# A change to a kernel

A Trainium2 kernel in Tile. Each change is traced through the code before it is run; then its result is given, and at the end why.

## The inputs

From the reference program:

~~~python
kernel_name = 'mk_pixart_seq_d1_seqx_r4_8f379d'
~~~

The reference program's inputs, by name, type and shape:

~~~text
x: float32 [8, 512, 256]
cond_1024: float32 [8, 256]
ctx_1024: float32 [8, 64, 256]
L0_xcond_ln_gamma: float32 [256]
L0_xcond_ln_beta: float32 [256]
L0_xcond_Wq: float32 [256, 256]
L0_xcond_Wk: float32 [256, 256]
L0_xcond_Wv: float32 [256, 256]
L0_xcond_router_W: float32 [768, 3]
L0_xcond_router_b: float32 [3]
L0_xcond_e_w1: float32 [3, 768, 512]
L0_xcond_e_b1: float32 [3, 512]
L0_xcond_e_w2: float32 [3, 512, 256]
L0_xcond_e_b2: float32 [3, 256]
L0_xcond_gate_w1: float32 [768, 256]
L0_xcond_gate_b1: float32 [256]
L0_xcond_gate_w2: float32 [256, 256]
L0_xcond_gate_b2: float32 [256]
L0_xcond_out_w: float32 [256, 256]
L0_xcond_out_b: float32 [256]
~~~

## The kernel

This version passes the check below.

~~~python
from contextlib import ExitStack
import concourse.bass as bass
import concourse.tile as tile
from concourse import mybir
from concourse.masks import make_identity
from concourse._compat import with_exitstack
F32 = mybir.dt.float32
AF = mybir.ActivationFunctionType
ALU = mybir.AluOpType
AX = mybir.AxisListType
PSUM = bass.MemoryType.PSUM
@with_exitstack
def kernel_body(
    ctx: ExitStack,
    tc: tile.TileContext,
    x: bass.AP,
    cond: bass.AP,
    context: bass.AP,
    ln_gamma: bass.AP,
    ln_beta: bass.AP,
    Wq: bass.AP,
    Wk: bass.AP,
    Wv: bass.AP,
    router_W: bass.AP,
    router_b: bass.AP,
    e_w1: bass.AP,
    e_b1: bass.AP,
    e_w2: bass.AP,
    e_b2: bass.AP,
    gate_w1: bass.AP,
    gate_b1: bass.AP,
    gate_w2: bass.AP,
    gate_b2: bass.AP,
    out_w: bass.AP,
    out_b: bass.AP,
    out: bass.AP,
):
    nc = tc.nc
    P = 128
    B, T, H = x.shape
    CT = context.shape[1]
    E, C3, RH = e_w1.shape
    KH = H // P
    NT = T // P
    RC = RH // P
    NE = E * RC
    NCH = NE + H // P
    G0 = E * RH
    R0 = G0 + H
    WC = R0 + E
    SC = CT + E
    LN_EPS = 1e-5
    SCALE = float(H) ** -0.5
    const = ctx.enter_context(tc.tile_pool(name="const", bufs=1))
    setup = ctx.enter_context(tc.tile_pool(name="setup", bufs=2))
    xpool = ctx.enter_context(tc.tile_pool(name="xpool", bufs=4))
    work = ctx.enter_context(tc.tile_pool(name="work", bufs=2))
    hpool = ctx.enter_context(tc.tile_pool(name="hpool", bufs=4))
    ps_h = ctx.enter_context(tc.tile_pool(name="ps_h", bufs=2, space=PSUM))
    ps_m = ctx.enter_context(tc.tile_pool(name="ps_m", bufs=2, space=PSUM))
    ps_o = ctx.enter_context(tc.tile_pool(name="ps_o", bufs=2, space=PSUM))
    def misc(name):
        return ps_m.tile([P, 512], F32, tag="m", name=name)
    x_sb = {}
    def load_x(b):
        x_sb[b] = xpool.tile([P, NT, H], F32, tag="x", name=f"x_{b}")
        nc.sync.dma_start(x_sb[b], x[b].rearrange("(t p) d -> p t d", p=P))
    def rows_of(w):
        return w.rearrange("(k p) n -> p k n", p=P)
    def weight(src, name, eng):
        t = const.tile([P, src.shape[0] // P, src.shape[1]], F32, tag=name, name=name)
        eng.dma_start(t, rows_of(src))
        return t
    ctx_sb = const.tile([P, B * CT // P, H], F32, tag="ctx_sb", name="ctx_sb")
    nc.sync.dma_start(ctx_sb, context.flatten_outer_dims().rearrange("(t p) d -> p t d", p=P))
    load_x(0)
    wv_sb = weight(Wv, "wv_sb", nc.scalar)
    wk_sb = weight(Wk, "wk_sb", nc.scalar)
    wq_sb = weight(Wq, "wq_sb", nc.scalar)
    NR = NE + 3 * KH + E * KH
    rows = const.tile([NR, P], F32, tag="rows", name="rows")
    r = 0
    for src, n in (
        (e_b1.rearrange("e (c p) -> (e c) p", p=P), NE),
        (gate_b1.rearrange("(c p) -> c p", p=P), KH),
        (ln_gamma.rearrange("(c p) -> c p", p=P), KH),
        (ln_beta.rearrange("(c p) -> c p", p=P), KH),
        (e_b2.rearrange("e (c p) -> (e c) p", p=P), E * KH),
    ):
        nc.sync.dma_start(rows[r : r + n, :], src)
        r += n
    cond_sb = const.tile([B, H], F32, tag="cond_sb", name="cond_sb")
    nc.sync.dma_start(cond_sb, cond)
    w1 = const.tile([P, 2 * KH, WC], F32, tag="w1", name="w1")
    for lo in (KH, 0):
        sl = slice(lo * P, (lo + KH) * P)
        for e in range(E):
            nc.gpsimd.dma_start(
                w1[:, lo : lo + KH, e * RH : (e + 1) * RH], rows_of(e_w1[e, sl, :])
            )
        nc.gpsimd.dma_start(w1[:, lo : lo + KH, G0:R0], rows_of(gate_w1[sl, :]))
        nc.gpsimd.dma_start(w1[:, lo : lo + KH, R0:WC], rows_of(router_W[sl, :]))
    anchor = slice(2 * H, 3 * H)
    rwc = const.tile([P, KH, E], F32, tag="rwc", name="rwc")
    nc.scalar.dma_start(rwc, rows_of(router_W[anchor, :]))
    def row_to_all(src, name):
        t = const.tile([P, src.shape[0]], F32, tag=name, name=name)
        nc.scalar.dma_start(t, src.partition_broadcast(P))
        return t
    rb_bc = row_to_all(router_b, "rb_bc")
    gb2_bc = row_to_all(gate_b2, "gb2_bc")
    ob_bc = row_to_all(out_b, "ob_bc")
    ow_sb = weight(out_w, "ow_sb", nc.scalar)
    gw2_sb = weight(gate_w2, "gw2_sb", nc.scalar)
    ident = const.tile([P, P], F32, tag="ident", name="ident")
    make_identity(nc, ident)
    eps_t = const.tile([P, 1], F32, tag="eps_t", name="eps_t")
    nc.vector.memset(eps_t, LN_EPS)
    cols = const.tile([P, NR], F32, tag="cols", name="cols")
    pt = misc("pt_rows")
    nc.tensor.transpose(pt[:, :NR], rows, ident[:NR, :NR])
    nc.vector.tensor_copy(cols, pt[:, :NR])
    b1_c = cols[:, :NCH]
    gamma_c = cols[:, NCH : NCH + KH]
    beta_c = cols[:, NCH + KH : NCH + 2 * KH]
    b2_c = cols[:, NCH + 2 * KH :]
    condT = const.tile([P, KH, B], F32, tag="condT", name="condT")
    pt = misc("pt_cond")
    for k in range(KH):
        nc.tensor.transpose(pt[:, k * B : (k + 1) * B], cond_sb[:, k * P : (k + 1) * P], ident[:B, :B])
    nc.vector.tensor_copy(condT.rearrange("p k b -> p (k b)"), pt[:, : KH * B])
    ctxT = const.tile([P, KH, B * CT], F32, tag="ctxT", name="ctxT")
    for k in range(KH):
        pt = misc(f"pt_ctx_{k}")
        for t in range(B * CT // P):
            nc.tensor.transpose(pt[:, t * P : (t + 1) * P], ctx_sb[:, t, k * P : (k + 1) * P], ident)
        nc.vector.tensor_copy(ctxT[:, k, :], pt)
    wqT = const.tile([P, KH, H], F32, tag="wqT", name="wqT")
    for k in range(KH):
        pt = misc(f"pt_wq_{k}")
        for i in range(KH):
            nc.tensor.transpose(pt[:, i * P : (i + 1) * P], wq_sb[:, i, k * P : (k + 1) * P], ident)
        nc.vector.tensor_copy(wqT[:, k, :], pt[:, :H])
    def project(w_sb, src, evacuate, name):
        for m in range(KH):
            ps = misc(f"ps_{name}_{m}")
            for k in range(KH):
                nc.tensor.matmul(
                    ps[:, : B * CT],
                    w_sb[:, k, m * P : (m + 1) * P],
                    src[:, k, :],
                    start=(k == 0),
                    stop=(k == KH - 1),
                )
            evacuate(m, ps[:, : B * CT])
    vT = const.tile([P, KH, B * CT], F32, tag="vT", name="vT")
    kT = const.tile([P, KH, B * CT], F32, tag="kT", name="kT")
    project(wv_sb, ctxT, lambda m, ps: nc.scalar.copy(vT[:, m, :], ps), "v")
    project(wk_sb, ctxT, lambda m, ps: nc.vector.tensor_copy(kT[:, m, :], ps), "k")
    mr = const.tile([P, KH, B, SC], F32, tag="mr", name="mr")
    def keep_m(m, ps):
        nc.vector.tensor_copy(mr[:, m, :, :CT], ps.rearrange("p (b c) -> p b c", c=CT))
        nc.gpsimd.tensor_copy(
            mr[:, m, :, CT:], w1[:, m, R0:WC].unsqueeze(1).to_broadcast([P, B, E])
        )
    project(wqT, kT, keep_m, "m")
    S = {}
    def normalize(b):
        xb = x_sb[b]
        st = work.tile([P, NT, nc.vector.BN_STATS_DIM], F32, tag="st", name=f"st_{b}")
        mv = work.tile([P, NT, nc.vector.BN_AGGR_DIM], F32, tag="mv", name=f"mv_{b}")
        for t in range(NT):
            nc.vector.bn_stats(st[:, t, :], xb[:, t, :])
            nc.vector.bn_aggr(mv[:, t, :], st[:, t, :])
        sd = work.tile([P, NT], F32, tag="sd", name=f"sd_{b}")
        nc.scalar.activation(sd, mv[:, :, 1], AF.Sqrt, bias=eps_t)
        rstd = work.tile([P, NT], F32, tag="rstd", name=f"rstd_{b}")
        nc.vector.reciprocal(rstd, sd)
        xn = work.tile([P, NT, H], F32, tag="xn", name=f"xn_{b}")
        for t in range(NT):
            nc.vector.tensor_scalar(
                xn[:, t, :], xb[:, t, :], mv[:, t, 0:1], rstd[:, t : t + 1], ALU.subtract, ALU.mult
            )
        S["xn", b] = xn
    def transpose_x(b):
        xn = S.pop(("xn", b))
        nxT = work.tile([P, KH, T], F32, tag="nxT", name=f"nxT_{b}")
        for k in range(KH):
            pt = misc(f"pt_x_{b}_{k}")
            for t in range(NT):
                nc.tensor.transpose(pt[:, t * P : (t + 1) * P], xn[:, t, k * P : (k + 1) * P], ident)
            nc.vector.tensor_scalar(
                nxT[:, k, :], pt, gamma_c[:, k : k + 1], beta_c[:, k : k + 1], ALU.mult, ALU.add
            )
        S["nxT", b] = nxT
    def scores(b):
        nxT = S["nxT", b]
        ps = misc(f"ps_s_{b}")[:, : NT * SC].rearrange("p (t c) -> p t c", c=SC)
        for t in range(NT):
            for k in range(KH):
                nc.tensor.matmul(
                    ps[:, t, :],
                    nxT[:, k, t * P : (t + 1) * P],
                    mr[:, k, b, :],
                    start=(k == 0),
                    stop=(k == KH - 1),
                )
        mx = work.tile([P, NT], F32, tag="mx", name=f"mx_{b}")
        nc.vector.tensor_reduce(mx, ps[:, :, :CT], AX.X, ALU.max)
        nmx = work.tile([P, NT], F32, tag="nmx", name=f"nmx_{b}")
        nc.vector.tensor_scalar_mul(nmx, mx, -SCALE)
        lg = work.tile([P, NT, E], F32, tag="lg", name=f"lg_{b}")
        nc.vector.tensor_tensor(
            lg, ps[:, :, CT:], rbias[:, b, :].unsqueeze(1).to_broadcast([P, NT, E]), ALU.add
        )
        w = work.tile([P, NT, CT], F32, tag="w", name=f"w_{b}")
        sm = work.tile([P, NT], F32, tag="sm", name=f"sm_{b}")
        for t in range(NT):
            nc.scalar.activation(
                w[:, t, :], ps[:, t, :CT], AF.Exp, bias=nmx[:, t : t + 1], scale=SCALE,
                accum_out=sm[:, t : t + 1],
            )
        rs = work.tile([P, NT], F32, tag="rs", name=f"rs_{b}")
        nc.vector.reciprocal(rs, sm)
        nc.vector.tensor_tensor(w, w, rs.unsqueeze(2).to_broadcast([P, NT, CT]), ALU.mult)
        S["w", b], S["lg", b] = w, lg
    def transpose_w(b):
        w = S.pop(("w", b))
        base = (b % 2) * CT
        wT = work.tile([P, T], F32, tag="wT", name=f"wT_{b}")
        pt = misc(f"pt_w_{b}")
        for j in range(NT // 2):
            nc.tensor.transpose(
                pt[:, j * P : (j + 1) * P], w[:, 2 * j : 2 * j + 2, :].rearrange("p t c -> p (t c)"), ident
            )
        for i in range(2):
            nc.vector.tensor_copy(
                wT[base : base + CT, :].rearrange("p (j i t) -> p i j t", i=2, t=P)[:, i],
                pt[i * CT : (i + 1) * CT, : NT // 2 * P].rearrange("p (j t) -> p j t", t=P),
            )
        S["wT", b] = wT
    def router(b):
        wT, vw, lg = S["wT", b], S["vw", b // 2], S.pop(("lg", b))
        base = (b % 2) * CT
        ps = misc(f"ps_r_{b}")[:, : NT * E].rearrange("p (t c) -> p t c", c=E)
        for t in range(NT):
            nc.tensor.matmul(
                ps[:, t, :],
                wT[base : base + CT, t * P : (t + 1) * P],
                vw[base : base + CT, R0:WC],
                start=True,
                stop=True,
            )
        nc.vector.tensor_tensor(lg, ps, lg, ALU.add)
        mx = work.tile([P, NT], F32, tag="rmx", name=f"rmx_{b}")
        nc.vector.tensor_reduce(mx, lg, AX.X, ALU.max)
        nc.vector.tensor_tensor(lg, lg, mx.unsqueeze(2).to_broadcast([P, NT, E]), ALU.subtract)
        ex = work.tile([P, NT, E], F32, tag="ex", name=f"ex_{b}")
        nc.scalar.activation(ex, lg, AF.Exp)
        sm = work.tile([P, NT], F32, tag="rsm", name=f"rsm_{b}")
        nc.vector.tensor_reduce(sm, ex, AX.X, ALU.add)
        rs = work.tile([P, NT], F32, tag="rrs", name=f"rrs_{b}")
        nc.vector.reciprocal(rs, sm)
        pr = work.tile([P, NT, E], F32, tag="pr", name=f"pr_{b}")
        nc.vector.tensor_tensor(pr, ex, rs.unsqueeze(2).to_broadcast([P, NT, E]), ALU.mult)
        S["pr", b] = pr
    def value_weights(j):
        vw = work.tile([P, WC], F32, tag="vw", name=f"vw_{j}")
        for n0 in range(0, WC, 512):
            n1 = min(n0 + 512, WC)
            ps = misc(f"ps_vw_{j}_{n0}")
            for k in range(KH):
                nc.tensor.matmul(
                    ps[:, : n1 - n0],
                    vT[:, k, j * 2 * CT : (j + 1) * 2 * CT],
                    w1[:, KH + k, n0:n1],
                    start=(k == 0),
                    stop=(k == KH - 1),
                )
            nc.vector.tensor_copy(vw[:, n0:n1], ps[:, : n1 - n0])
        S["vw", j] = vw
    abias = const.tile([P, NCH, B], F32, tag="abias", name="abias")
    rbias = const.tile([P, B, E], F32, tag="rbias", name="rbias")
    def anchor_router():
        ps = misc("ps_rb")
        for b in range(B):
            cb = setup.tile([P, KH, P], F32, tag="cb", name=f"cb_{b}")
            nc.gpsimd.tensor_copy(cb, condT[:, :, b : b + 1].to_broadcast([P, KH, P]))
            for k in range(KH):
                nc.tensor.matmul(
                    ps[:, b * E : (b + 1) * E], cb[:, k, :], rwc[:, k, :],
                    start=(k == 0), stop=(k == KH - 1),
                )
        nc.vector.tensor_tensor(
            rbias,
            ps[:, : B * E].rearrange("p (b e) -> p b e", e=E),
            rb_bc.unsqueeze(1).to_broadcast([P, B, E]),
            ALU.add,
        )
    def anchor_first_layer():
        ps = misc("ps_ab")
        for g in range(E + 1):
            src, n = (e_w1[g, anchor, :], RC) if g < E else (gate_w1[anchor, :], KH)
            wa = setup.tile([P, KH, RH], F32, tag="wa", name=f"wa_{g}")
            nc.gpsimd.dma_start(wa[:, :, : n * P], rows_of(src))
            for i in range(n):
                c = g * RC + i
                for k in range(KH):
                    nc.tensor.matmul(
                        ps[:, c * B : (c + 1) * B], wa[:, k, i * P : (i + 1) * P], condT[:, k, :],
                        start=(k == 0), stop=(k == KH - 1),
                    )
        nc.vector.tensor_tensor(
            abias,
            ps[:, : NCH * B].rearrange("p (c b) -> p c b", b=B),
            b1_c.unsqueeze(2).to_broadcast([P, NCH, B]),
            ALU.add,
        )
    w2o = const.tile([P, NE, H], F32, tag="w2o", name="w2o")
    b2o = const.tile([P, E, H], F32, tag="b2o", name="b2o")
    def second_layer(e):
        w2 = setup.tile([P, RC, H], F32, tag="w2", name=f"w2_{e}")
        nc.gpsimd.dma_start(w2, rows_of(e_w2[e]))
        for i in range(RC):
            c = e * RC + i
            pt = misc(f"pt_w2_{c}")
            for k in range(KH):
                nc.tensor.transpose(pt[:, k * P : (k + 1) * P], w2[:, i, k * P : (k + 1) * P], ident)
            w2T = setup.tile([P, KH, P], F32, tag="w2T", name=f"w2T_{c}")
            nc.vector.tensor_copy(w2T.rearrange("p k c -> p (k c)"), pt[:, : KH * P])
            ps = misc(f"ps_w2o_{c}")
            for k in range(KH):
                nc.tensor.matmul(
                    ps[:, :H], w2T[:, k, :], ow_sb[:, k, :], start=(k == 0), stop=(k == KH - 1)
                )
            nc.vector.tensor_copy(w2o[:, c, :], ps[:, :H])
        bb = setup.tile([P, KH, P], F32, tag="cb", name=f"bb_{e}")
        nc.gpsimd.tensor_copy(
            bb, b2_c[:, e * KH : (e + 1) * KH].unsqueeze(2).to_broadcast([P, KH, P])
        )
        ps = misc(f"ps_b2o_{e}")
        for k in range(KH):
            nc.tensor.matmul(ps[:, :H], bb[:, k, :], ow_sb[:, k, :], start=(k == 0), stop=(k == KH - 1))
        nc.vector.tensor_copy(b2o[:, e, :], ps[:, :H])
    def first_layer(b, c):
        nxT, wT, vw = S["nxT", b], S["wT", b], S["vw", b // 2]
        base = (b % 2) * CT
        sl = slice(c * P, (c + 1) * P)
        if c % RC == 0:
            g = c // RC
            S["h", b, g] = hpool.tile([P, RC, T], F32, tag="h", name=f"h_{b}_{g}")
        h = S["h", b, c // RC]
        ps = ps_h.tile([P, T], F32, tag="h", name=f"ps_h_{b}_{c}")
        for k in range(KH):
            nc.tensor.matmul(ps, w1[:, k, sl], nxT[:, k, :], start=(k == 0), stop=False)
        nc.tensor.matmul(
            ps, vw[base : base + CT, sl], wT[base : base + CT, :], start=False, stop=True
        )
        nc.scalar.activation(h[:, c % RC, :], ps, AF.Silu, bias=abias[:, c, b : b + 1])
    def outputs(b, t):
        pr = S["pr", b]
        ts = slice(t * P, (t + 1) * P)
        ps = ps_o.tile([P, E + 1, H], F32, tag="o", name=f"ps_o_{b}_{t}")
        for g in range(E + 1):
            n = RC if g < E else KH
            h = S["h", b, g]
            for i in range(n):
                rhs = w2o[:, g * RC + i, :] if g < E else gw2_sb[:, i, :]
                nc.tensor.matmul(ps[:, g, :], h[:, i, ts], rhs, start=(i == 0), stop=(i == n - 1))
        acc = work.tile([P, H], F32, tag="acc", name=f"acc_{b}_{t}")
        for e in range(E):
            nc.vector.scalar_tensor_tensor(
                acc, b2o[:, e, :], pr[:, t, e : e + 1], acc if e else ob_bc, ALU.mult, ALU.add
            )
        for e in range(E):
            nc.vector.scalar_tensor_tensor(
                acc, ps[:, e, :], pr[:, t, e : e + 1], acc, ALU.mult, ALU.add
            )
        gt = work.tile([P, H], F32, tag="gt", name=f"gt_{b}_{t}")
        nc.vector.tensor_tensor(gt, ps[:, E, :], gb2_bc, ALU.add)
        nc.scalar.activation(gt, gt, AF.Sigmoid)
        nc.vector.tensor_tensor(acc, acc, gt, ALU.mult)
        y = work.tile([P, H], F32, tag="y", name=f"y_{b}_{t}")
        nc.gpsimd.tensor_tensor(y, acc, x_sb[b][:, t, :], ALU.add)
        nc.sync.dma_start(out[b, ts, :], y)
    load_x(1)
    normalize(0)
    transpose_x(0)
    anchor_router()
    scores(0)
    value_weights(0)
    transpose_w(0)
    router(0)
    anchor_first_layer()
    load_x(2)
    for b in range(B):
        after = {}
        if b == 0:
            for e in range(E):
                after.setdefault(4 * e + 3, []).append((second_layer, e))
        if b + 1 < B:
            after.setdefault(0, []).append((normalize, b + 1))
            after.setdefault(2, []).append((transpose_x, b + 1))
            after.setdefault(5, []).append((scores, b + 1))
            if (b + 1) % 2 == 0:
                after.setdefault(7, []).append((value_weights, (b + 1) // 2))
            after.setdefault(9, []).append((transpose_w, b + 1))
            after.setdefault(12, []).append((router, b + 1))
        for c in range(NCH):
            first_layer(b, c)
            for step, arg in after.get(c, ()):
                step(arg)
        for t in range(NT):
            outputs(b, t)
        if b + 3 < B:
            load_x(b + 3)
_INS = ["x", "cond_1024", "ctx_1024"] + [
    "L0_xcond_" + n
    for n in (
        "ln_gamma", "ln_beta", "Wq", "Wk", "Wv", "router_W", "router_b", "e_w1", "e_b1", "e_w2",
        "e_b2", "gate_w1", "gate_b1", "gate_w2", "gate_b2", "out_w", "out_b",
    )
]
_OUTS = [((8, 512, 256), "float32")]
def kernel(**inputs):
    import numpy as _np
    import concourse.bacc as _bacc
    import concourse.tile as _tile
    from concourse import mybir as _mybir
    from concourse.bass_utils import run_bass_kernel_spmd as _run
    nc = _bacc.Bacc("TRN2", target_bir_lowering=False, num_devices=1)
    arrays, args = {}, []
    for name in _INS:
        a = _np.ascontiguousarray(inputs[name])
        arrays[f"in_{name}_dram"] = a
        args.append(nc.dram_tensor(f"in_{name}_dram", a.shape, _mybir.dt.from_np(a.dtype), kind="ExternalInput").ap())
    for i, (shape, dtype) in enumerate(_OUTS):
        dt = _mybir.dt.from_np(_np.dtype(dtype))
        args.append(nc.dram_tensor(f"out_{i}_dram", shape, dt, kind="ExternalOutput").ap())
    with _tile.TileContext(nc) as tc:
        kernel_body(tc, *args)
    r = _run(nc, [arrays], core_ids=[0])
    got = tuple(r.results[0][f"out_{i}_dram"] for i in range(len(_OUTS)))
    return got[0]
~~~

## The check

Each version is built for the chip and then run in the instruction-level simulator with its race detector on. The run must end, and the outputs must be finite and agree with the reference within bounds. A version can fail by a data race, a semaphore race, a deadlock, NaN or inf, wrong values, a read of memory that it has not written, or a refusal by the build. The simulator fills memory that was never written with NaN and refuses most reads of bytes that still belong to an earlier tile. Tile gives a tile its slot at its first write; tiles of one tag take their slots in the order in which the code first writes them, while other ready work may be reordered; a deadlock over slots is found when the kernel is built.

## Change 1, to the kernel above

~~~diff
--- before.py
+++ after.py
@@ -47,36 +47,47 @@
     NCH = NE + H // P
     G0 = E * RH
     R0 = G0 + H
-    WC = R0 + E
     SC = CT + E
+    NP = B // 2
     LN_EPS = 1e-5
     SCALE = float(H) ** -0.5
     const = ctx.enter_context(tc.tile_pool(name="const", bufs=1))
     setup = ctx.enter_context(tc.tile_pool(name="setup", bufs=2))
     xpool = ctx.enter_context(tc.tile_pool(name="xpool", bufs=4))
+    npool = ctx.enter_context(tc.tile_pool(name="npool", bufs=4))
     work = ctx.enter_context(tc.tile_pool(name="work", bufs=2))
-    hpool = ctx.enter_context(tc.tile_pool(name="hpool", bufs=4))
-    ps_h = ctx.enter_context(tc.tile_pool(name="ps_h", bufs=2, space=PSUM))
+    hpool = ctx.enter_context(tc.tile_pool(name="hpool", bufs=1))
+    ps_h = ctx.enter_context(tc.tile_pool(name="ps_h", bufs=6, space=PSUM))
     ps_m = ctx.enter_context(tc.tile_pool(name="ps_m", bufs=2, space=PSUM))
-    ps_o = ctx.enter_context(tc.tile_pool(name="ps_o", bufs=2, space=PSUM))
     def misc(name):
         return ps_m.tile([P, 512], F32, tag="m", name=name)
+    def bank(name):
+        return ps_h.tile([P, 512], F32, tag="h", name=name)
+    def h_tile(i, g, name):
+        return hpool.tile([P, RC if g < E else KH, T], F32, tag=f"h{i}{g}", name=name)
     x_sb = {}
     def load_x(b):
         x_sb[b] = xpool.tile([P, NT, H], F32, tag="x", name=f"x_{b}")
         nc.sync.dma_start(x_sb[b], x[b].rearrange("(t p) d -> p t d", p=P))
     def rows_of(w):
         return w.rearrange("(k p) n -> p k n", p=P)
-    def weight(src, name, eng):
-        t = const.tile([P, src.shape[0] // P, src.shape[1]], F32, tag=name, name=name)
-        eng.dma_start(t, rows_of(src))
+    def row_to_all(src, name):
+        t = const.tile([P, src.shape[0]], F32, tag=name, name=name)
+        nc.gpsimd.dma_start(t, src.partition_broadcast(P))
         return t
-    ctx_sb = const.tile([P, B * CT // P, H], F32, tag="ctx_sb", name="ctx_sb")
-    nc.sync.dma_start(ctx_sb, context.flatten_outer_dims().rearrange("(t p) d -> p t d", p=P))
-    load_x(0)
-    wv_sb = weight(Wv, "wv_sb", nc.scalar)
-    wk_sb = weight(Wk, "wk_sb", nc.scalar)
-    wq_sb = weight(Wq, "wq_sb", nc.scalar)
+    NX = B * CT // P
+    scr = h_tile(1, 2, "scr_ctx").rearrange("p r t -> p (r t)")
+    ctx_sb = scr[:, : NX * H].rearrange("p (t d) -> p t d", d=H)
+    ctxT = scr[:, NX * H : NX * H + KH * B * CT].rearrange("p (k c) -> p k c", c=B * CT)
+    scr = h_tile(1, 1, "scr_w").rearrange("p r t -> p (r t)")
+    wk_sb, wq_sb, wqT, wv_sb = (
+        scr[:, i * KH * H : (i + 1) * KH * H].rearrange("p (k n) -> p k n", n=H) for i in range(4)
+    )
+    scr = h_tile(0, 2, "scr_k").rearrange("p r t -> p (r t)")
+    kT = scr[:, : KH * B * CT].rearrange("p (k c) -> p k c", c=B * CT)
+    rwb = scr[:, KH * B * CT : KH * B * CT + KH * E * P].rearrange("p (k e q) -> p k e q", e=E, q=P)
+    scr = h_tile(0, 1, "scr_r").rearrange("p r t -> p (r t)")
+    rab = scr[:, : KH * E * P].rearrange("p (k e q) -> p k e q", e=E, q=P)
     NR = NE + 3 * KH + E * KH
     rows = const.tile([NR, P], F32, tag="rows", name="rows")
     r = 0
@@ -87,83 +98,155 @@
         (ln_beta.rearrange("(c p) -> c p", p=P), KH),
         (e_b2.rearrange("e (c p) -> (e c) p", p=P), E * KH),
     ):
-        nc.sync.dma_start(rows[r : r + n, :], src)
+        nc.gpsimd.dma_start(rows[r : r + n, :], src)
         r += n
     cond_sb = const.tile([B, H], F32, tag="cond_sb", name="cond_sb")
-    nc.sync.dma_start(cond_sb, cond)
-    w1 = const.tile([P, 2 * KH, WC], F32, tag="w1", name="w1")
-    for lo in (KH, 0):
-        sl = slice(lo * P, (lo + KH) * P)
-        for e in range(E):
-            nc.gpsimd.dma_start(
-                w1[:, lo : lo + KH, e * RH : (e + 1) * RH], rows_of(e_w1[e, sl, :])
-            )
-        nc.gpsimd.dma_start(w1[:, lo : lo + KH, G0:R0], rows_of(gate_w1[sl, :]))
-        nc.gpsimd.dma_start(w1[:, lo : lo + KH, R0:WC], rows_of(router_W[sl, :]))
+    nc.gpsimd.dma_start(cond_sb, cond)
     anchor = slice(2 * H, 3 * H)
-    rwc = const.tile([P, KH, E], F32, tag="rwc", name="rwc")
-    nc.scalar.dma_start(rwc, rows_of(router_W[anchor, :]))
-    def row_to_all(src, name):
-        t = const.tile([P, src.shape[0]], F32, tag=name, name=name)
-        nc.scalar.dma_start(t, src.partition_broadcast(P))
-        return t
+    rw = const.tile([P, 3 * KH, E], F32, tag="rw", name="rw")
+    nc.gpsimd.dma_start(rw, rows_of(router_W))
     rb_bc = row_to_all(router_b, "rb_bc")
+    nc.sync.dma_start(ctx_sb, context.flatten_outer_dims().rearrange("(t p) d -> p t d", p=P))
+    nc.scalar.dma_start(wk_sb, rows_of(Wk))
+    nc.scalar.dma_start(wq_sb, rows_of(Wq))
+    load_x(0)
+    load_x(1)
+    nc.scalar.dma_start(wv_sb, rows_of(Wv))
+    w1 = const.tile([P, 2 * KH, R0], F32, tag="w1", name="w1")
+    wa = {}
+    def load_first(g):
+        src, n = (e_w1[g], RH) if g < E else (gate_w1, H)
+        cs = slice(g * RH, g * RH + n)
+        nc.scalar.dma_start(w1[:, KH:, cs], rows_of(src[H : 2 * H, :]))
+        nc.sync.dma_start(w1[:, :KH, cs], rows_of(src[:H, :]))
+        wa[g] = setup.tile([P, KH, RH], F32, tag="wl", name=f"wa_{g}")
+        nc.scalar.dma_start(wa[g][:, :, :n], rows_of(src[anchor, :]))
+    load_first(0)
+    load_first(1)
     gb2_bc = row_to_all(gate_b2, "gb2_bc")
     ob_bc = row_to_all(out_b, "ob_bc")
-    ow_sb = weight(out_w, "ow_sb", nc.scalar)
-    gw2_sb = weight(gate_w2, "gw2_sb", nc.scalar)
     ident = const.tile([P, P], F32, tag="ident", name="ident")
     make_identity(nc, ident)
     eps_t = const.tile([P, 1], F32, tag="eps_t", name="eps_t")
     nc.vector.memset(eps_t, LN_EPS)
     cols = const.tile([P, NR], F32, tag="cols", name="cols")
-    pt = misc("pt_rows")
-    nc.tensor.transpose(pt[:, :NR], rows, ident[:NR, :NR])
-    nc.vector.tensor_copy(cols, pt[:, :NR])
     b1_c = cols[:, :NCH]
     gamma_c = cols[:, NCH : NCH + KH]
     beta_c = cols[:, NCH + KH : NCH + 2 * KH]
     b2_c = cols[:, NCH + 2 * KH :]
     condT = const.tile([P, KH, B], F32, tag="condT", name="condT")
-    pt = misc("pt_cond")
-    for k in range(KH):
-        nc.tensor.transpose(pt[:, k * B : (k + 1) * B], cond_sb[:, k * P : (k + 1) * P], ident[:B, :B])
-    nc.vector.tensor_copy(condT.rearrange("p k b -> p (k b)"), pt[:, : KH * B])
-    ctxT = const.tile([P, KH, B * CT], F32, tag="ctxT", name="ctxT")
-    for k in range(KH):
-        pt = misc(f"pt_ctx_{k}")
-        for t in range(B * CT // P):
-            nc.tensor.transpose(pt[:, t * P : (t + 1) * P], ctx_sb[:, t, k * P : (k + 1) * P], ident)
-        nc.vector.tensor_copy(ctxT[:, k, :], pt)
-    wqT = const.tile([P, KH, H], F32, tag="wqT", name="wqT")
-    for k in range(KH):
-        pt = misc(f"pt_wq_{k}")
-        for i in range(KH):
-            nc.tensor.transpose(pt[:, i * P : (i + 1) * P], wq_sb[:, i, k * P : (k + 1) * P], ident)
-        nc.vector.tensor_copy(wqT[:, k, :], pt[:, :H])
+    def small_transposes():
+        pt = bank("pt_rows")
+        nc.tensor.transpose(pt[:, :NR], rows, ident[:NR, :NR])
+        nc.vector.tensor_copy(cols, pt[:, :NR])
+        pt = bank("pt_cond")
+        for k in range(KH):
+            nc.tensor.transpose(
+                pt[:, k * B : (k + 1) * B], cond_sb[:, k * P : (k + 1) * P], ident[:B, :B]
+            )
+        nc.vector.tensor_copy(condT.rearrange("p k b -> p (k b)"), pt[:, : KH * B])
+    def context_transposes():
+        for k in range(KH):
+            pt = bank(f"pt_ctx_{k}")
+            for t in range(NX):
+                nc.tensor.transpose(
+                    pt[:, t * P : (t + 1) * P], ctx_sb[:, t, k * P : (k + 1) * P], ident
+                )
+            (nc.scalar.copy if k else nc.vector.tensor_copy)(ctxT[:, k, :], pt)
+    def wq_transposes():
+        pt = bank("pt_wq")
+        for k in range(KH):
+            for i in range(KH):
+                nc.tensor.transpose(
+                    pt[:, k * H + i * P : k * H + (i + 1) * P], wq_sb[:, i, k * P : (k + 1) * P], ident
+                )
+        nc.scalar.copy(wqT.rearrange("p k n -> p (k n)"), pt)
+    vT = const.tile([P, KH, B * CT], F32, tag="vT", name="vT")
+    mr = const.tile([P, KH, B, SC], F32, tag="mr", name="mr")
     def project(w_sb, src, evacuate, name):
         for m in range(KH):
-            ps = misc(f"ps_{name}_{m}")
+            ps = bank(f"ps_{name}_{m}")
             for k in range(KH):
                 nc.tensor.matmul(
-                    ps[:, : B * CT],
-                    w_sb[:, k, m * P : (m + 1) * P],
-                    src[:, k, :],
-                    start=(k == 0),
-                    stop=(k == KH - 1),
-                )
-            evacuate(m, ps[:, : B * CT])
-    vT = const.tile([P, KH, B * CT], F32, tag="vT", name="vT")
-    kT = const.tile([P, KH, B * CT], F32, tag="kT", name="kT")
-    project(wv_sb, ctxT, lambda m, ps: nc.scalar.copy(vT[:, m, :], ps), "v")
-    project(wk_sb, ctxT, lambda m, ps: nc.vector.tensor_copy(kT[:, m, :], ps), "k")
-    mr = const.tile([P, KH, B, SC], F32, tag="mr", name="mr")
+                    ps, w_sb[:, k, m * P : (m + 1) * P], src[:, k, :], start=(k == 0), stop=(k == KH - 1)
+                )
+            evacuate(m, ps)
     def keep_m(m, ps):
         nc.vector.tensor_copy(mr[:, m, :, :CT], ps.rearrange("p (b c) -> p b c", c=CT))
         nc.gpsimd.tensor_copy(
-            mr[:, m, :, CT:], w1[:, m, R0:WC].unsqueeze(1).to_broadcast([P, B, E])
+            mr[:, m, :, CT:], rw[:, m, :].unsqueeze(1).to_broadcast([P, B, E])
         )
-    project(wqT, kT, keep_m, "m")
+    rbias = const.tile([P, B, E], F32, tag="rbias", name="rbias")
+    vr = const.tile([P, B, E, CT], F32, tag="vr", name="vr")
+    def router_setup():
+        nc.gpsimd.tensor_copy(rab, rw[:, 2 * KH :, :].unsqueeze(3).to_broadcast([P, KH, E, P]))
+        nc.gpsimd.tensor_copy(rwb, rw[:, KH : 2 * KH, :].unsqueeze(3).to_broadcast([P, KH, E, P]))
+        ps = bank("ps_rb")
+        for e in range(E):
+            for k in range(KH):
+                nc.tensor.matmul(
+                    ps[:, e * B : (e + 1) * B], rab[:, k, e, :], condT[:, k, :],
+                    start=(k == 0), stop=(k == KH - 1),
+                )
+        for e in range(E):
+            nc.vector.tensor_scalar(
+                rbias[:, :, e], ps[:, e * B : (e + 1) * B], rb_bc[:, e : e + 1], None, ALU.add
+            )
+        for e in range(E):
+            ps = bank(f"ps_vr_{e}")
+            for k in range(KH):
+                nc.tensor.matmul(ps, rwb[:, k, e, :], vT[:, k, :], start=(k == 0), stop=(k == KH - 1))
+            nc.vector.tensor_copy(vr[:, :, e, :], ps.rearrange("p (b c) -> p b c", c=CT))
+    abias = const.tile([P, NCH, B], F32, tag="abias", name="abias")
+    def anchor_first_layer(g):
+        n = RC if g < E else KH
+        ps = misc(f"ps_ab_{g}")
+        for i in range(n):
+            for k in range(KH):
+                nc.tensor.matmul(
+                    ps[:, i * B : (i + 1) * B], wa[g][:, k, i * P : (i + 1) * P], condT[:, k, :],
+                    start=(k == 0), stop=(k == KH - 1),
+                )
+        cs = slice(g * RC, g * RC + n)
+        nc.vector.tensor_tensor(
+            abias[:, cs, :],
+            ps[:, : n * B].rearrange("p (c b) -> p c b", b=B),
+            b1_c[:, cs].unsqueeze(2).to_broadcast([P, n, B]),
+            ALU.add,
+        )
+    w2o = const.tile([P, NE, H], F32, tag="w2o", name="w2o")
+    b2o = const.tile([P, E, H], F32, tag="b2o", name="b2o")
+    w2 = {}
+    def load_second(e):
+        w2[e] = setup.tile([P, RC, H], F32, tag="wl", name=f"w2_{e}")
+        nc.sync.dma_start(w2[e], rows_of(e_w2[e]))
+    def second_layer(e):
+        w2T = setup.tile([P, KH, RH], F32, tag="w2T", name=f"w2T_{e}", bufs=1)
+        for k in range(KH):
+            pt = misc(f"pt_w2_{e}_{k}")
+            for i in range(RC):
+                nc.tensor.transpose(
+                    pt[:, i * P : (i + 1) * P], w2[e][:, i, k * P : (k + 1) * P], ident
+                )
+            nc.vector.tensor_copy(w2T[:, k, :], pt)
+        for i in range(0, RC, 2):
+            ps = misc(f"ps_w2o_{e}_{i}")
+            for d in range(2):
+                for k in range(KH):
+                    nc.tensor.matmul(
+                        ps[:, d * H : (d + 1) * H], w2T[:, k, (i + d) * P : (i + d + 1) * P], ow_sb[:, k, :],
+                        start=(k == 0), stop=(k == KH - 1),
+                    )
+            c = e * RC + i
+            nc.vector.tensor_copy(w2o[:, c : c + 2, :].rearrange("p c n -> p (c n)"), ps)
+        bb = setup.tile([P, KH, P], F32, tag="bb", name=f"bb_{e}", bufs=1)
+        nc.gpsimd.tensor_copy(
+            bb, b2_c[:, e * KH : (e + 1) * KH].unsqueeze(2).to_broadcast([P, KH, P])
+        )
+        ps = misc(f"ps_b2o_{e}")
+        for k in range(KH):
+            nc.tensor.matmul(ps[:, :H], bb[:, k, :], ow_sb[:, k, :], start=(k == 0), stop=(k == KH - 1))
+        nc.vector.tensor_copy(b2o[:, e, :], ps[:, :H])
     S = {}
     def normalize(b):
         xb = x_sb[b]
@@ -184,7 +267,7 @@
         S["xn", b] = xn
     def transpose_x(b):
         xn = S.pop(("xn", b))
-        nxT = work.tile([P, KH, T], F32, tag="nxT", name=f"nxT_{b}")
+        nxT = npool.tile([P, KH, T], F32, tag="nxT", name=f"nxT_{b}")
         for k in range(KH):
             pt = misc(f"pt_x_{b}_{k}")
             for t in range(NT):
@@ -194,7 +277,10 @@
             )
         S["nxT", b] = nxT
     def scores(b):
-        nxT = S["nxT", b]
+        nxT, j, i = S["nxT", b], b // 2, b % 2
+        if i == 0:
+            S["w", j] = work.tile([P, NT, 2, CT], F32, tag="w", name=f"w_{j}")
+        w = S["w", j][:, :, i, :]
         ps = misc(f"ps_s_{b}")[:, : NT * SC].rearrange("p (t c) -> p t c", c=SC)
         for t in range(NT):
             for k in range(KH):
@@ -213,7 +299,6 @@
         nc.vector.tensor_tensor(
             lg, ps[:, :, CT:], rbias[:, b, :].unsqueeze(1).to_broadcast([P, NT, E]), ALU.add
         )
-        w = work.tile([P, NT, CT], F32, tag="w", name=f"w_{b}")
         sm = work.tile([P, NT], F32, tag="sm", name=f"sm_{b}")
         for t in range(NT):
             nc.scalar.activation(
@@ -223,35 +308,30 @@
         rs = work.tile([P, NT], F32, tag="rs", name=f"rs_{b}")
         nc.vector.reciprocal(rs, sm)
         nc.vector.tensor_tensor(w, w, rs.unsqueeze(2).to_broadcast([P, NT, CT]), ALU.mult)
-        S["w", b], S["lg", b] = w, lg
-    def transpose_w(b):
-        w = S.pop(("w", b))
-        base = (b % 2) * CT
-        wT = work.tile([P, T], F32, tag="wT", name=f"wT_{b}")
-        pt = misc(f"pt_w_{b}")
-        for j in range(NT // 2):
+        S["lg", b] = lg
+    def transpose_w(j):
+        w = S["w", j]
+        wT = work.tile([P, T], F32, tag="wT", name=f"wT_{j}")
+        pt = misc(f"pt_w_{j}")
+        for t in range(NT):
             nc.tensor.transpose(
-                pt[:, j * P : (j + 1) * P], w[:, 2 * j : 2 * j + 2, :].rearrange("p t c -> p (t c)"), ident
-            )
-        for i in range(2):
-            nc.vector.tensor_copy(
-                wT[base : base + CT, :].rearrange("p (j i t) -> p i j t", i=2, t=P)[:, i],
-                pt[i * CT : (i + 1) * CT, : NT // 2 * P].rearrange("p (j t) -> p j t", t=P),
-            )
-        S["wT", b] = wT
+                pt[:, t * P : (t + 1) * P], w[:, t, :, :].rearrange("p i c -> p (i c)"), ident
+            )
+        nc.vector.tensor_copy(wT, pt)
+        S["wT", j] = wT
     def router(b):
-        wT, vw, lg = S["wT", b], S["vw", b // 2], S.pop(("lg", b))
-        base = (b % 2) * CT
-        ps = misc(f"ps_r_{b}")[:, : NT * E].rearrange("p (t c) -> p t c", c=E)
-        for t in range(NT):
-            nc.tensor.matmul(
-                ps[:, t, :],
-                wT[base : base + CT, t * P : (t + 1) * P],
-                vw[base : base + CT, R0:WC],
-                start=True,
-                stop=True,
-            )
-        nc.vector.tensor_tensor(lg, ps, lg, ALU.add)
+        j, i = b // 2, b % 2
+        w, lg = S["w", j][:, :, i, :], S.pop(("lg", b))
+        pv = work.tile([P, NT, E, CT], F32, tag="pv", name=f"pv_{b}", bufs=1)
+        nc.vector.tensor_tensor(
+            pv,
+            w.unsqueeze(2).to_broadcast([P, NT, E, CT]),
+            vr[:, b, :, :].unsqueeze(1).to_broadcast([P, NT, E, CT]),
+            ALU.mult,
+        )
+        le = work.tile([P, NT, E], F32, tag="le", name=f"le_{b}")
+        nc.vector.tensor_reduce(le, pv, AX.X, ALU.add)
+        nc.vector.tensor_tensor(lg, le, lg, ALU.add)
         mx = work.tile([P, NT], F32, tag="rmx", name=f"rmx_{b}")
         nc.vector.tensor_reduce(mx, lg, AX.X, ALU.max)
         nc.vector.tensor_tensor(lg, lg, mx.unsqueeze(2).to_broadcast([P, NT, E]), ALU.subtract)
@@ -261,112 +341,58 @@
         nc.vector.tensor_reduce(sm, ex, AX.X, ALU.add)
         rs = work.tile([P, NT], F32, tag="rrs", name=f"rrs_{b}")
         nc.vector.reciprocal(rs, sm)
-        pr = work.tile([P, NT, E], F32, tag="pr", name=f"pr_{b}")
+        pr = npool.tile([P, NT, E], F32, tag="pr", name=f"pr_{b}")
         nc.vector.tensor_tensor(pr, ex, rs.unsqueeze(2).to_broadcast([P, NT, E]), ALU.mult)
         S["pr", b] = pr
-    def value_weights(j):
-        vw = work.tile([P, WC], F32, tag="vw", name=f"vw_{j}")
-        for n0 in range(0, WC, 512):
-            n1 = min(n0 + 512, WC)
-            ps = misc(f"ps_vw_{j}_{n0}")
+    def value_weights(j, g):
+        if g == 0:
+            S["vw", j] = work.tile([P, R0], F32, tag="vw", name=f"vw_{j}")
+        vw = S["vw", j]
+        n0, n1 = g * RH, min((g + 1) * RH, R0)
+        ps = misc(f"ps_vw_{j}_{g}")
+        for k in range(KH):
+            nc.tensor.matmul(
+                ps[:, : n1 - n0],
+                vT[:, k, j * 2 * CT : (j + 1) * 2 * CT],
+                w1[:, KH + k, n0:n1],
+                start=(k == 0),
+                stop=(k == KH - 1),
+            )
+        nc.vector.tensor_copy(vw[:, n0:n1], ps[:, : n1 - n0])
+    def first_layer(j, c0):
+        wT, vw = S["wT", j], S["vw", j]
+        g = c0 // RC
+        if c0 % RC == 0:
+            for i in range(2):
+                S["h", i, g] = h_tile(i, g, f"h_{2 * j + i}_{g}")
+        cs = [(c, i) for c in (c0, c0 + 1) for i in range(2)]
+        ps = {(c, i): bank(f"ps_h_{2 * j + i}_{c}") for c, i in cs}
+        for c, i in cs:
+            half = slice(i * CT, (i + 1) * CT)
+            nc.tensor.matmul(
+                ps[c, i], vw[half, c * P : (c + 1) * P], wT[half, :], start=True, stop=False
+            )
+        for c, i in cs:
+            b = 2 * j + i
             for k in range(KH):
                 nc.tensor.matmul(
-                    ps[:, : n1 - n0],
-                    vT[:, k, j * 2 * CT : (j + 1) * 2 * CT],
-                    w1[:, KH + k, n0:n1],
-                    start=(k == 0),
-                    stop=(k == KH - 1),
-                )
-            nc.vector.tensor_copy(vw[:, n0:n1], ps[:, : n1 - n0])
-        S["vw", j] = vw
-    abias = const.tile([P, NCH, B], F32, tag="abias", name="abias")
-    rbias = const.tile([P, B, E], F32, tag="rbias", name="rbias")
-    def anchor_router():
-        ps = misc("ps_rb")
-        for b in range(B):
-            cb = setup.tile([P, KH, P], F32, tag="cb", name=f"cb_{b}")
-            nc.gpsimd.tensor_copy(cb, condT[:, :, b : b + 1].to_broadcast([P, KH, P]))
-            for k in range(KH):
-                nc.tensor.matmul(
-                    ps[:, b * E : (b + 1) * E], cb[:, k, :], rwc[:, k, :],
-                    start=(k == 0), stop=(k == KH - 1),
-                )
-        nc.vector.tensor_tensor(
-            rbias,
-            ps[:, : B * E].rearrange("p (b e) -> p b e", e=E),
-            rb_bc.unsqueeze(1).to_broadcast([P, B, E]),
-            ALU.add,
-        )
-    def anchor_first_layer():
-        ps = misc("ps_ab")
-        for g in range(E + 1):
-            src, n = (e_w1[g, anchor, :], RC) if g < E else (gate_w1[anchor, :], KH)
-            wa = setup.tile([P, KH, RH], F32, tag="wa", name=f"wa_{g}")
-            nc.gpsimd.dma_start(wa[:, :, : n * P], rows_of(src))
-            for i in range(n):
-                c = g * RC + i
-                for k in range(KH):
-                    nc.tensor.matmul(
-                        ps[:, c * B : (c + 1) * B], wa[:, k, i * P : (i + 1) * P], condT[:, k, :],
-                        start=(k == 0), stop=(k == KH - 1),
-                    )
-        nc.vector.tensor_tensor(
-            abias,
-            ps[:, : NCH * B].rearrange("p (c b) -> p c b", b=B),
-            b1_c.unsqueeze(2).to_broadcast([P, NCH, B]),
-            ALU.add,
-        )
-    w2o = const.tile([P, NE, H], F32, tag="w2o", name="w2o")
-    b2o = const.tile([P, E, H], F32, tag="b2o", name="b2o")
-    def second_layer(e):
-        w2 = setup.tile([P, RC, H], F32, tag="w2", name=f"w2_{e}")
-        nc.gpsimd.dma_start(w2, rows_of(e_w2[e]))
-        for i in range(RC):
-            c = e * RC + i
-            pt = misc(f"pt_w2_{c}")
-            for k in range(KH):
-                nc.tensor.transpose(pt[:, k * P : (k + 1) * P], w2[:, i, k * P : (k + 1) * P], ident)
-            w2T = setup.tile([P, KH, P], F32, tag="w2T", name=f"w2T_{c}")
-            nc.vector.tensor_copy(w2T.rearrange("p k c -> p (k c)"), pt[:, : KH * P])
-            ps = misc(f"ps_w2o_{c}")
-            for k in range(KH):
-                nc.tensor.matmul(
-                    ps[:, :H], w2T[:, k, :], ow_sb[:, k, :], start=(k == 0), stop=(k == KH - 1)
-                )
-            nc.vector.tensor_copy(w2o[:, c, :], ps[:, :H])
-        bb = setup.tile([P, KH, P], F32, tag="cb", name=f"bb_{e}")
-        nc.gpsimd.tensor_copy(
-            bb, b2_c[:, e * KH : (e + 1) * KH].unsqueeze(2).to_broadcast([P, KH, P])
-        )
-        ps = misc(f"ps_b2o_{e}")
-        for k in range(KH):
-            nc.tensor.matmul(ps[:, :H], bb[:, k, :], ow_sb[:, k, :], start=(k == 0), stop=(k == KH - 1))
-        nc.vector.tensor_copy(b2o[:, e, :], ps[:, :H])
-    def first_layer(b, c):
-        nxT, wT, vw = S["nxT", b], S["wT", b], S["vw", b // 2]
-        base = (b % 2) * CT
-        sl = slice(c * P, (c + 1) * P)
-        if c % RC == 0:
-            g = c // RC
-            S["h", b, g] = hpool.tile([P, RC, T], F32, tag="h", name=f"h_{b}_{g}")
-        h = S["h", b, c // RC]
-        ps = ps_h.tile([P, T], F32, tag="h", name=f"ps_h_{b}_{c}")
-        for k in range(KH):
-            nc.tensor.matmul(ps, w1[:, k, sl], nxT[:, k, :], start=(k == 0), stop=False)
-        nc.tensor.matmul(
-            ps, vw[base : base + CT, sl], wT[base : base + CT, :], start=False, stop=True
-        )
-        nc.scalar.activation(h[:, c % RC, :], ps, AF.Silu, bias=abias[:, c, b : b + 1])
+                    ps[c, i], w1[:, k, c * P : (c + 1) * P], S["nxT", b][:, k, :],
+                    start=False, stop=(k == KH - 1),
+                )
+            nc.scalar.activation(
+                S["h", i, g][:, c % RC, :], ps[c, i], AF.Silu, bias=abias[:, c, b : b + 1]
+            )
     def outputs(b, t):
-        pr = S["pr", b]
+        pr, i = S["pr", b], b % 2
         ts = slice(t * P, (t + 1) * P)
-        ps = ps_o.tile([P, E + 1, H], F32, tag="o", name=f"ps_o_{b}_{t}")
+        po = [bank(f"ps_o_{b}_{t}_{d}") for d in range(2)]
         for g in range(E + 1):
             n = RC if g < E else KH
-            h = S["h", b, g]
-            for i in range(n):
-                rhs = w2o[:, g * RC + i, :] if g < E else gw2_sb[:, i, :]
-                nc.tensor.matmul(ps[:, g, :], h[:, i, ts], rhs, start=(i == 0), stop=(i == n - 1))
+            h = S["h", i, g]
+            out_g = po[g // 2][:, g % 2 * H : (g % 2 + 1) * H]
+            for q in range(n):
+                rhs = w2o[:, g * RC + q, :] if g < E else gw2_sb[:, q, :]
+                nc.tensor.matmul(out_g, h[:, q, ts], rhs, start=(q == 0), stop=(q == n - 1))
         acc = work.tile([P, H], F32, tag="acc", name=f"acc_{b}_{t}")
         for e in range(E):
             nc.vector.scalar_tensor_tensor(
@@ -374,46 +400,74 @@
             )
         for e in range(E):
             nc.vector.scalar_tensor_tensor(
-                acc, ps[:, e, :], pr[:, t, e : e + 1], acc, ALU.mult, ALU.add
+                acc, po[e // 2][:, e % 2 * H : (e % 2 + 1) * H], pr[:, t, e : e + 1], acc,
+                ALU.mult, ALU.add,
             )
         gt = work.tile([P, H], F32, tag="gt", name=f"gt_{b}_{t}")
-        nc.vector.tensor_tensor(gt, ps[:, E, :], gb2_bc, ALU.add)
+        nc.vector.tensor_tensor(gt, po[1][:, H:], gb2_bc, ALU.add)
         nc.scalar.activation(gt, gt, AF.Sigmoid)
         nc.vector.tensor_tensor(acc, acc, gt, ALU.mult)
         y = work.tile([P, H], F32, tag="y", name=f"y_{b}_{t}")
         nc.gpsimd.tensor_tensor(y, acc, x_sb[b][:, t, :], ALU.add)
         nc.sync.dma_start(out[b, ts, :], y)
-    load_x(1)
-    normalize(0)
-    transpose_x(0)
-    anchor_router()
-    scores(0)
-    value_weights(0)
-    transpose_w(0)
-    router(0)
-    anchor_first_layer()
-    load_x(2)
-    for b in range(B):
-        after = {}
-        if b == 0:
-            for e in range(E):
-                after.setdefault(4 * e + 3, []).append((second_layer, e))
-        if b + 1 < B:
-            after.setdefault(0, []).append((normalize, b + 1))
-            after.setdefault(2, []).append((transpose_x, b + 1))
-            after.setdefault(5, []).append((scores, b + 1))
-            if (b + 1) % 2 == 0:
-                after.setdefault(7, []).append((value_weights, (b + 1) // 2))
-            after.setdefault(9, []).append((transpose_w, b + 1))
-            after.setdefault(12, []).append((router, b + 1))
-        for c in range(NCH):
-            first_layer(b, c)
-            for step, arg in after.get(c, ()):
-                step(arg)
-        for t in range(NT):
-            outputs(b, t)
-        if b + 3 < B:
-            load_x(b + 3)
+    ow_sb = const.tile([P, KH, H], F32, tag="ow_sb", name="ow_sb")
+    gw2_sb = const.tile([P, KH, H], F32, tag="gw2_sb", name="gw2_sb")
+    with tc.manual_schedule(engines={mybir.EngineType.PE}):
+        context_transposes()
+        wq_transposes()
+        project(wk_sb, ctxT, lambda m, ps: nc.scalar.copy(kT[:, m, :], ps), "k")
+        small_transposes()
+        normalize(0)
+        transpose_x(0)
+        project(wqT, kT, keep_m, "m")
+        normalize(1)
+        transpose_x(1)
+        scores(0)
+        scores(1)
+        project(wv_sb, ctxT, lambda m, ps: nc.scalar.copy(vT[:, m, :], ps), "v")
+        router_setup()
+        value_weights(0, 0)
+        transpose_w(0)
+        router(0)
+        router(1)
+        anchor_first_layer(0)
+        load_first(2)
+        load_first(3)
+        nc.sync.dma_start(ow_sb, rows_of(out_w))
+        nc.sync.dma_start(gw2_sb, rows_of(gate_w2))
+        for j in range(NP):
+            after = {}
+            def behind(n, *step):
+                after.setdefault(n, []).append(step)
+            if j == 0:
+                for n, g in enumerate((1, 2, 3)):
+                    behind(2 * n, value_weights, 0, g)
+                    behind(2 * n, anchor_first_layer, g)
+                for e in range(E):
+                    behind(2 * e, load_second, e)
+                    behind(2 * e + 1 if e < E - 1 else 6, second_layer, e)
+            if j + 1 < NP:
+                b0 = 2 * j + 2
+                behind(0, load_x, b0)
+                behind(0, load_x, b0 + 1)
+                behind(1, normalize, b0)
+                behind(2, normalize, b0 + 1)
+                behind(2, transpose_x, b0)
+                behind(3, transpose_x, b0 + 1)
+                behind(4, scores, b0)
+                behind(4, scores, b0 + 1)
+                for g in range(E + 1):
+                    behind(5 + g // 2, value_weights, j + 1, g)
+                behind(6, transpose_w, j + 1)
+                behind(6, router, b0)
+                behind(6, router, b0 + 1)
+            for n in range(NCH // 2):
+                first_layer(j, 2 * n)
+                for step, *args in after.get(n, ()):
+                    step(*args)
+            for i in range(2):
+                for t in range(NT):
+                    outputs(2 * j + i, t)
 _INS = ["x", "cond_1024", "ctx_1024"] + [
     "L0_xcond_" + n
     for n in (
~~~

### Trace

1. The hunks in order.
- Pools: `npool` (bufs=4) is new, `hpool` has bufs=1 with tags `h{i}{g}`, `ps_h` has 6 banks, `ps_o` is gone. `WC` goes.
- Setup scratch: `ctx_sb`, `ctxT`, `wk_sb`, `wq_sb`, `wqT`, `wv_sb`, `kT`, `rwb` and `rab` become slices of h tiles.
- Loads: `rw` replaces `rwc` and the router columns of `w1`. `load_first(g)` writes `w1` and `wa[g]` (tag `wl`).
- Transposes and projections use `bank(...)`; `router_setup` builds `rbias` and `vr`.
- `anchor_first_layer(g)` works per group. `load_second(e)` writes `w2[e]`, also tag `wl`. `second_layer` uses `w2T` and `bb` with bufs=1.
- `scores`, `transpose_w`, `router`, `value_weights`, `first_layer` and `outputs` work on pairs of batches.
- The driver is wrapped in `tc.manual_schedule(engines={mybir.EngineType.PE})` with new `behind` tables.

2. Sizes: B=8, T=512, H=256, P=128, so KH=2 and NT=4. The old `tensor_copy(ctxT[:, k, :], pt)` with 512 columns gives CT=64. The new full-bank copies of `pt` with RC blocks give RC=4 and RH=512; E=3 fits `po` with two halves in each of two banks. So NE=12, NCH=14, G0=1536, R0=1792, NR=12+6+6=24.

3. PSUM: `ps_h` takes 6 banks of 2 KiB and `ps_m` 2, which is 8, exactly the PSUM. Does `bank` hold each output? `wqT` fills 2*256=512 columns, `project` 512. These fit.

4. SBUF per partition, in bytes padded to 32.
- const: rows 512, cond_sb 1024, rw 96, rb_bc 32, w1 28672, gb2_bc and ob_bc 2048, ident 512, eps_t 32, cols 96, condT 64, vT 4096, mr 4288, rbias 96, vr 6144, abias 448, w2o 12288, b2o 3072, ow_sb and gw2_sb 4096. Sum 67616.
- setup: 2*4096+4096+1024=13312. xpool: 16384. npool: 16384+256=16640.
- hpool: 6*8192+2*4096=57344.
- work: xn 8192, w 4096, wT 4096, pv 3072, vw 14336, acc, gt and y 6144, small tiles about 1216. Sum 41152, with a BN_STATS_DIM of 6.
- Total 212448. The Trainium skill's SBUF page gives about 208 KiB usable on trn2, which is 212992. It fits by a few hundred bytes, a thin margin, with nothing printed that exceeds it.

5. Scratch in h tiles: `scr_ctx` holds 1024+1024=2048 of 2048 floats, `scr_w` 4*512=2048, `scr_k` 1024+768=1792, `scr_r` 768. Do h tiles overwrite live scratch? `h_0_1` and `h_1_1` are first written at c0=4, and `h_0_2` and `h_1_2` at c0=8. All scratch readers are issued before the j loop, and the single slot per tag makes the new tile wait for them. This closes.

6. `first_layer` accumulates: for each (c, i), the vw matmul has `start=True, stop=False`, then two matmuls have `start=False`. Each (c, i) has its own bank, so no other group clears its bits between them. Four of six banks are taken and the Silu activations free them. In `outputs`, group g=0 ends before g=1 starts in `po[0]`, so clearing bits there does no harm.

7. Group readiness: `behind(2 * n, value_weights, 0, g)` with (n, g) = (0,1), (1,2), (2,3) gives keys 0, 2 and 4. Group 1 is first needed at n=2, group 2 at n=4 and group 3 at n=6. `anchor_first_layer(g)` has the same keys. The `vw` and `abias` columns are therefore written before they are read.

8. Tag `wl` has bufs=2. Writes in code order:
- `load_first(0)`: wa_0 in slot 0.
- `load_first(1)`: wa_1 in slot 1.
- `anchor_first_layer(0)` reads wa_0 and frees slot 0.
- `load_first(2)`: wa_2 in slot 0.
- `load_first(3)`: wa_3 needs slot 1, freed by `anchor_first_layer(1)`.

Does wa_3 stall anything? Its DMA is on the scalar queue, while `anchor_first_layer(1)` sits at key 0, behind `first_layer(0, 0)` and `value_weights(0, 1)`. Those matmuls need 4 of 6 banks, and the preceding `ps_rb` and `ps_vr` banks are freed by Vector. So PE reaches `anchor_first_layer(1)` without later Scalar work, slot 1 is freed and wa_3 is written.

9. Next `wl` tile: `behind(2 * e, load_second, e)` puts `load_second(0)` at key 0. It makes `w2_0` and writes it with `nc.sync.dma_start(w2[e], rows_of(e_w2[e]))`. Both slots are then held: wa_2 in slot 0 and wa_3 in slot 1. Who frees them? wa_2 is last read by `anchor_first_layer(2)`, at key 2. wa_3 is last read by `anchor_first_layer(3)`, at key 4.

10. Who reads `w2_0`? `behind(2 * e + 1 if e < E - 1 else 6, second_layer, e)` gives keys 1, 3 and 6 for e=0, 1, 2. `second_layer(0)` at key 1 issues `nc.tensor.transpose(..., w2[e][:, i, k * P : (k + 1) * P], ident)`. On PE the code order is n=0 with its steps, `first_layer(0, 2)`, `second_layer(0)`, `first_layer(0, 4)`, `value_weights(0, 2)`, `anchor_first_layer(2)`.

The chain is: the `second_layer(0)` transposes need the `w2_0` DMA; that needs slot 0; slot 0 needs the `anchor_first_layer(2)` matmuls; those stand after the transposes on PE, whose order the `manual_schedule` block evidently keeps as written. This is a cycle.

11. Can reordering escape it, if the block's order on PE were looser than its name says? `pt_w2_0_0` and `ps_ab_2` both come from `misc`, tag `m`. Tiles of a tag are first written in code order, so `ps_ab_2` cannot be written before `pt_w2_0_0`, whose first write is the transpose that reads `w2_0`. Could `w2_0` take a slot before wa_2 or wa_3? No: both are `wl` tiles written earlier in the code. The cycle closes under either reading.

12. Step 8's fine case and step 10 differ in one fact: the anchor that frees wa_1 is at key 0, before any reader of wa_3, while the one that frees wa_2 is at key 2, after the reader of `w2_0` at key 1.

13. Remaining places: `xpool` has four slots and `load_x(2)`, `load_x(3)` take the free two. At j=1, x_4 waits for the `outputs` of batch 0, issued earlier. `nxT` and `pr` have four slots for two pairs. `pv`, `w2T` and `bb` with bufs=1 are released by readers that follow directly. `vr` and `rbias` are full before `router(0)`, and `rbias` is written later in the code than `scores(0)` reads it.

14. That last clause needs a trace. `scores(0)` and `scores(1)` are called before `router_setup()`, and `scores` reads `rbias[:, b, :]` in the `lg` addition. `rbias` has no writer before that, so the read is of unwritten bytes. This is a second fault, but it shows only when the program runs.

15. Weighing: the `wl` cycle is certain and is found while the kernel is built, before simulation. The unwritten `rbias` read would be a failure in the simulator, later. The forecast is a deadlock over the `wl` slots between `w2_0`, wa_2 and the PE order.

Verdict before the run: it deadlocks (chance of passing: 2 in 100).

### Result

The version deadlocked.

~~~text
DeadlockException: Deadlock detected!
Tile x_4_1104 (needed by I-1105, InstDMACopy from kernel.py::71) is waiting for a slot of tag 'x' of pool 'xpool' (bufs=4); all of that tag's slots are held by x_0_98, x_1_100, x_2_424, x_3_426.
Tile bb_1_613 (needed by I-614, InstTensorCopy from kernel.py::243) is waiting for a slot of tag 'bb' of pool 'setup' (bufs=1); all of that tag's slots are held by bb_0_473.
Tile w2_0_422 (needed by I-423, InstDMACopy from kernel.py::222) is waiting for a slot of tag 'wl' of pool 'setup' (bufs=2); all of that tag's slots are held by wa_2_378, wa_3_382.
If the tiles on a line above must be live at the same time, raise bufs= for their tag or give some of them another tag.
  line 494, in kernel: with _tile.TileContext(nc) as tc:
~~~

## Trying a fix

Steps 9 and 10 found it: `w2_0_422` lacks a `wl` slot, held by `wa_2_378` and `wa_3_382`; `bb_1_613` and `x_4_1104` wait downstream. The reader `second_layer(0)` must follow `anchor_first_layer(2)`. Step 14's early `rbias` read needs mending too.

~~~diff
--- before.py
+++ after.py
@@ -423,8 +423,8 @@
         normalize(1)
         transpose_x(1)
+        project(wv_sb, ctxT, lambda m, ps: nc.scalar.copy(vT[:, m, :], ps), "v")
+        router_setup()
         scores(0)
         scores(1)
-        project(wv_sb, ctxT, lambda m, ps: nc.scalar.copy(vT[:, m, :], ps), "v")
-        router_setup()
         value_weights(0, 0)
         transpose_w(0)
@@ -446,5 +446,5 @@
                 for e in range(E):
                     behind(2 * e, load_second, e)
-                    behind(2 * e + 1 if e < E - 1 else 6, second_layer, e)
+                    behind(2 * e + 3 if e < E - 1 else 6, second_layer, e)
             if j + 1 < NP:
                 b0 = 2 * j + 2
~~~

`second_layer` moves to keys 3, 5 and 6. The anchors at keys 2 and 4 free slots for `w2_0` and `w2_1`, and `second_layer(0)` at key 3 frees one for `w2_2`; each release precedes its reader. `router_setup` now writes `rbias` before `scores(0)`. No tile grows, so the thin margin stays. The remaining risk is a simulator fault in the rewritten pair code that the deadlock hid; that seems less likely than a pass. Chance of passing: 84 in 100.

The patched version passed the check.

The run confirms both hunks together in the simulator; the patched version was not run on a chip. The `rbias` hunk was not tested alone. The patch cures the cycle with no slot added. Its cost is that `scores(0)` now follows the `wv_sb` projection and the `vr` matmuls, which it does not need. "moves to keys 3, 5 and 6" overstates: `second_layer(2)` was already at 6. That the other two lines wait "downstream" is inferred. The try's pairing of slots is swapped if Tile gives out slots as they come free: `second_layer(0)` at key 3 stands ahead of the anchor at key 4 on PE, so its slot goes to `w2_1`, the earlier tile, and the anchor's slot to `w2_2`. Each reader still follows the release that it needs.

## Why change 1 failed

The deciding rule is that, when all slots of a tag are held, a tile gets one only after the last use of a holder, and tiles of one tag are first written in code order. Where a reader of the waiting tile stands ahead of the last use of every holder, on one engine in fixed order, the circle closes.

Before the change, `wa` and `w2` had tags of their own, and `anchor_first_layer()` ran whole before the batch loop. For `rbias` the rule is that a writer stands before its reader in the code; `anchor_router()` stood before `scores(0)`.

On a chip. The build stops while the instructions are being ordered, so no program exists and nothing reaches a chip.

The trace in hindsight. Steps 9 to 11 decided it. The message names the waiting tile and the holders of step 9, and the version that moves the reader of step 10 behind the anchor passes. Step 10 took from its name that `manual_schedule` keeps PE order; step 11 reached the cycle without that. Step 4 assumed a BN_STATS_DIM of 6 for its 212448 bytes. The second fault, in step 14, is real in the code, but the deadlock stopped the build before it could show; the patched version removes it by calling `router_setup()` before `scores(0)`, so no run showed it alone.

To carry over. When more tiles share a tag than it has slots, list the tiles in first-write order. For each tile that finds all slots held, check that the last use of some holder can finish without waiting for that tile, be it through data, the fixed order of an engine or the order of another tag.
